# A change to a kernel

A Trainium2 kernel in Tile for eight cores. Each change is traced through the code before it is run; then its result is given, and at the end why.

## The inputs

From the reference program:

~~~python
kernel_name = 'mk_prb_d1_jaxref_r8_c9dc63'
_drawn_inputs = setup_float32
def setup_float32(seed: int=0):
    np.random.seed(seed)
    _w = jnp.asarray
    def _L0_attn_setup():
        import jax, jax.numpy as jnp
        import numpy as np
        HEADS = 16
        SCALE = 8.0
        EPS = 1e-12
        def _l2norm(t):
            n = jnp.sqrt(jnp.sum(t * t, axis=-1, keepdims=True))
            return t / jnp.maximum(n, EPS)
        key = jax.random.key(0)
        k0, k1, k2, k3, k4 = jax.random.split(key, 5)
        b, n, d = (1, 512, 128)
        w_scale = 1.0 / np.sqrt(d)
        return {'x': jax.random.normal(k0, (b, n, d), dtype=jnp.float32), 'Wq': jax.random.normal(k1, (d, d), dtype=jnp.float32) * w_scale, 'Wk': jax.random.normal(k2, (d, d), dtype=jnp.float32) * w_scale, 'Wv': jax.random.normal(k3, (d, d), dtype=jnp.float32) * w_scale, 'Wo': jax.random.normal(k4, (d, d), dtype=jnp.float32) * w_scale}
    _L0_attn_in = _L0_attn_setup()
    def _L0_ffn_setup():
        import jax, jax.numpy as jnp
        import numpy as np
        B, S, H, M, E, K = (4, 256, 128, 512, 8, 2)
        key = jax.random.key(0)
        ks = jax.random.split(key, 6)
        x = jax.random.normal(ks[0], (B, S, H), dtype=jnp.float32)
        Wr = jax.random.normal(ks[1], (E, H), dtype=jnp.float32) * (1.0 / np.sqrt(H))
        W1 = jax.random.normal(ks[2], (E, M, H), dtype=jnp.float32) * np.sqrt(2.0 / (H + M))
        b1 = jax.random.normal(ks[3], (E, M), dtype=jnp.float32) * 1e-06
        W2 = jax.random.normal(ks[4], (E, H, M), dtype=jnp.float32) * np.sqrt(2.0 / (H + M))
        b2 = jax.random.normal(ks[5], (E, H), dtype=jnp.float32) * 1e-06
        return {'x': x, 'Wr': Wr, 'W1': W1, 'b1': b1, 'W2': W2, 'b2': b2}
    _L0_ffn_in = _L0_ffn_setup()
    _d = {'L0_attn_x': _L0_attn_in['x'], 'L0_attn_Wq': _L0_attn_in['Wq'], 'L0_attn_Wk': _L0_attn_in['Wk'], 'L0_attn_Wv': _L0_attn_in['Wv'], 'L0_attn_Wo': _L0_attn_in['Wo'], 'L0_ffn_Wr': _L0_ffn_in['Wr'], 'L0_ffn_W1': _L0_ffn_in['W1'], 'L0_ffn_b1': _L0_ffn_in['b1'], 'L0_ffn_W2': _L0_ffn_in['W2'], 'L0_ffn_b2': _L0_ffn_in['b2']}
    _x0 = _d['L0_attn_x']
    _d['L0_attn_x'] = jax.random.normal(jax.random.fold_in(jax.random.key(0), 1), (16, 512, 128), dtype=_x0.dtype)
    del _x0
    return _d
def setup_float32(seed=0):
    import zlib
    import numpy as np
    out = dict(_drawn_inputs(seed))
    spreads = {}
    factors = {}
    for name, (base, spread) in spreads.items():
        noise = np.random.default_rng([zlib.crc32(name.encode()), seed]).standard_normal(out[name].shape)
        drawn = base * np.exp(spread * noise) if base else spread * noise
        out[name] = jnp.asarray(drawn.astype(out[name].dtype))
    for name, factor in factors.items():
        out[name] = (out[name] * factor).astype(out[name].dtype)
    return out
def setup_inputs():
    return {k: jnp.asarray(v).astype(jnp.bfloat16) for k, v in setup_float32(0).items()}
~~~

## The kernel

This version passes the check below. Lines that stand in the diff are not repeated here, as marked.

~~~python
# ... lines 1 to 13 stand in the diff
    return {"L0_attn_x": (("core_a", "core_b", "hbm"), None, None)}
def kernel(tc, ins, outs):
    nc = tc.nc
    x = ins["L0_attn_x"]
    W1, b1, W2, b2 = (ins["L0_ffn_" + n] for n in ("W1", "b1", "W2", "b2"))
    out = outs[0][:, :, :]
    with (
        tc.sbuf_pool(name="const", bufs=1) as cp,
        tc.sbuf_pool(name="work", bufs=2) as wp,
        tc.sbuf_pool(name="epool", bufs=5) as ep,
# ... lines 24 to 49 stand in the diff
        for i in range(2):
            nc.sync.dma_start_transpose(w1f[:, :, i * 2048:(i + 1) * 2048], W1r[i * 2048:(i + 1) * 2048])
            nc.sync.dma_start_transpose(w2f[:, :, i * 512:(i + 1) * 512], W2r[i * 512:(i + 1) * 512])
# ... lines 53 to 119 stand in the diff
        nc.scalar.copy(wall[:, 0:384], pw[:])
        stats(0)
        prs = []
        for i in range(2):
            pr = pu.tile([128, 2, 512], F32, name="pr", tag="u")
            for j in range(2):
                nc.tensor.matmul(pr[:, j, 0:384], lhsT=xT[:, i * 2 + j], rhs=wall[:, 0:384], start=True, stop=True)
            sq = wp.tile([128, 2, 256], F32, name="sq")
            nc.scalar.activation(sq[:], pr[:, :, 0:256], AF.Square)
            prs.append((pr, sq))
        def proj1(i):
            for j in range(2):
                t = 4 + i * 2 + j
# ... lines 133 to 250 stand in the diff
            for t in range(4):
                nc.tensor.transpose(pk[:, t], qk1[:, t, 128:256], ident[:])
# ... lines 253 to 296 stand in the diff
            nc.vector.reciprocal(gw[:, 0], gw[:, 0])
            nc.vector.tensor_tensor(gw[:, 1], gw[:, 1], gw[:, 0], op=ALU.mult)
            for k in range(2):
# ... lines 300 to 323 stand in the diff
                nc.tensor.transpose(pb[:, c], b1s[:, c * 128:(c + 1) * 128], ident[0:8, 0:8])
            nc.vector.tensor_copy(b1T[:], pb[:])
        def gate_T():
# ... lines 327 to 471 stand in the diff
~~~

## The check

Each version is built for the chip and then run in the instruction-level simulator with its race detector on. The run must end, and the outputs must be finite and agree with the reference within bounds. A version can fail by a data race, a semaphore race, a deadlock, NaN or inf, wrong values, a read of memory that it has not written, or a refusal by the build. The simulator fills memory that was never written with NaN and refuses most reads of bytes that still belong to an earlier tile. Tile gives a tile its slot at its first write; tiles of one tag take their slots in the order in which the code first writes them, while other ready work may be reordered; a deadlock over slots is found when the kernel is built.

## Change 1, to the kernel above

~~~diff
--- before.py
+++ after.py
@@ -1,13 +1,13 @@
 from concourse import mybir
 import concourse.bass as bass
 from concourse.masks import make_identity
-from concourse.kernels.custom_comms.mesh import tile_mesh_allgather_device
 BF = mybir.dt.bfloat16
 F32 = mybir.dt.float32
 U32 = mybir.dt.uint32
 AF = mybir.ActivationFunctionType
 ALU = mybir.AluOpType
 AX = mybir.AxisListType
+ET = mybir.EngineType
 CORES = [list(range(8))]
 CAP = 64
 def input_shard_spec():
@@ -24,26 +24,30 @@
         tc.psum_pool(name="pu", bufs=2) as pu,
         tc.psum_pool(name="pav", bufs=1) as pav,
         tc.psum_pool(name="pm", bufs=2) as pm,
-        tc.manual_schedule(engines={mybir.EngineType.PE, mybir.EngineType.Activation, mybir.EngineType.DVE}),
+        tc.manual_schedule(engines={ET.PE, ET.Activation, ET.DVE}),
     ):
-        x_sb = cp.tile([128, 8, 128], BF, name="x_sb")
-        xT = cp.tile([128, 8, 128], BF, name="xT")
-        w1T = cp.tile([128, 8, 4, 128], BF, name="w1T")
-        w2T = cp.tile([128, 4, 8, 128], BF, name="w2T")
-        wqkv = cp.tile([128, 3, 128], BF, name="wqkv")
-        wr = cp.tile([8, 128], BF, name="wr")
-        wo = cp.tile([128, 128], BF, name="wo")
-        b1s = cp.tile([8, 512], BF, name="b1s")
-        b2s = cp.tile([8, 128], BF, name="b2s")
+        def T(shape, dt, name):
+            return cp.tile(shape, dt, name=name)
+        x_sb = T([128, 8, 128], BF, "x_sb")
+        x2 = T([128, 4, 256], BF, "x2")
+        xT = T([128, 8, 128], BF, "xT")
+        w1T = T([128, 8, 4, 128], BF, "w1T")
+        w2T = T([128, 4, 8, 128], BF, "w2T")
+        wqkv = T([128, 3, 128], BF, "wqkv")
+        wr = T([8, 128], BF, "wr")
+        wo = T([128, 128], BF, "wo")
+        b1s = T([8, 512], BF, "b1s")
+        b2s = T([8, 128], BF, "b2s")
         xr = x.rearrange("b (t p) d -> p (b t) d", p=128)
         xTf = xT[:].rearrange("p t i -> p (t i)").unsqueeze(1)
-        for i, n in enumerate(("Wq", "Wk", "Wv")):
-            nc.scalar.dma_start(out=wqkv[:, i], in_=ins["L0_attn_" + n][:, :])
-        for b in range(2):
-            nc.sync.dma_start_transpose(xTf[:, :, b * 512:(b + 1) * 512], x[b])
-            nc.sync.dma_start(out=x_sb[:, b * 4:b * 4 + 4], in_=xr[:, b * 4:b * 4 + 4])
-            if b == 0:
-                nc.sync.dma_start(out=wr[:], in_=ins["L0_ffn_Wr"][:, :])
+        nc.scalar.dma_start(out=wqkv[:, 0], in_=ins["L0_attn_Wq"][:, :])
+        nc.scalar.dma_start(out=wqkv[:, 1], in_=ins["L0_attn_Wk"][:, :])
+        nc.sync.dma_start_transpose(xTf[:, :, 0:512], x[0])
+        nc.sync.dma_start(out=wqkv[:, 2], in_=ins["L0_attn_Wv"][:, :])
+        nc.sync.dma_start(out=x_sb[:, 0:4], in_=xr[:, 0:4])
+        nc.sync.dma_start_transpose(xTf[:, :, 512:1024], x[1])
+        nc.sync.dma_start(out=x_sb[:, 4:8], in_=xr[:, 4:8])
+        nc.sync.dma_start(out=wr[:], in_=ins["L0_ffn_Wr"][:, :])
         w1f = w1T[:].rearrange("p e c m -> p (e c m)").unsqueeze(1)
         w2f = w2T[:].rearrange("p c e h -> p c (e h)")
         W1r, W2r = W1.rearrange("e m h -> (e m) h"), W2.rearrange("e h m -> (e h) m")
@@ -53,67 +57,68 @@
         nc.sync.dma_start(out=b1s[:], in_=b1[:, :])
         nc.sync.dma_start(out=wo[:], in_=ins["L0_attn_Wo"][:, :])
         nc.sync.dma_start(out=b2s[:], in_=b2[:, :])
-        eps = cp.tile([128, 1], F32, name="eps")
+        nc.sync.dma_start(out=x2[:], in_=x.rearrange("b (t p k) d -> p (b t) (k d)", p=128, k=2))
+        eps = T([128, 1], F32, "eps")
         nc.gpsimd.memset(eps[:], 1e-5)
-        ident = cp.tile([128, 128], BF, name="ident")
+        ident = T([128, 128], BF, "ident")
         make_identity(nc, ident[:])
-        msk = cp.tile([128, 16], F32, name="msk")
+        msk = T([128, 16], F32, "msk")
         nc.gpsimd.memset(msk[:], 1.0)
         nc.gpsimd.affine_select(msk[:], msk[:], pattern=[[-8, 16]], compare_op=ALU.is_ge, fill=0.0, base=0, channel_multiplier=1)
         nc.gpsimd.affine_select(msk[:], msk[:], pattern=[[8, 16]], compare_op=ALU.is_ge, fill=0.0, base=7, channel_multiplier=-1)
-        va = cp.tile([128, 8, 16, 9], BF, name="va")
+        va = T([128, 8, 16, 9], BF, "va")
         for b in range(2):
             nc.gpsimd.memset(va[:, b * 4:b * 4 + 4, :, 8:9], 1.0)
-        tri = cp.tile([128, 128], BF, name="tri")
+        tri = T([128, 128], BF, "tri")
         nc.gpsimd.memset(tri[:], 1.0)
         nc.gpsimd.affine_select(tri[:], tri[:], pattern=[[1, 128]], compare_op=ALU.is_gt, fill=0.0, base=0, channel_multiplier=-1)
-        iota8 = cp.tile([128, 8], F32, name="iota8")
+        iota8 = T([128, 8], F32, "iota8")
         nc.gpsimd.iota(iota8[:], pattern=[[1, 8]], base=0, channel_multiplier=0, allow_small_or_imprecise_dtypes=True)
-        iotac = cp.tile([128, CAP, 8], BF, name="iotac")
-        nc.gpsimd.iota(iotac[:], pattern=[[1, CAP], [0, 8]], base=1, channel_multiplier=0, allow_small_or_imprecise_dtypes=True)
-        iota256 = cp.tile([128, 256], BF, name="iota256")
-        nc.gpsimd.iota(iota256[:], pattern=[[1, 256]], base=0, channel_multiplier=0, allow_small_or_imprecise_dtypes=True)
-        inf = cp.tile([128, 8, 8, 2], BF, name="inf")
+        iotac = T([128, CAP], BF, "iotac")
+        nc.gpsimd.iota(iotac[:], pattern=[[1, CAP]], base=1, channel_multiplier=0, allow_small_or_imprecise_dtypes=True)
+        iota256 = T([128, 256], BF, "iota256")
+        nc.gpsimd.iota(iota256[:], pattern=[[1, 2], [2, 128]], base=0, channel_multiplier=0, allow_small_or_imprecise_dtypes=True)
+        inf = T([128, 8, 8, 2], BF, "inf")
         for par in range(2):
             nc.gpsimd.iota(inf[:, par::2, :, 0], pattern=[[0, 4], [0, 8]], base=128 * par, channel_multiplier=1, allow_small_or_imprecise_dtypes=True)
-        wall = cp.tile([128, 400], BF, name="wall")
-        st = cp.tile([128, 8, 6], F32, name="st")
-        mv = cp.tile([128, 8, 2], F32, name="mv")
-        std = cp.tile([128, 8], F32, name="std")
-        stdx = cp.tile([128, 1], F32, name="stdx")
-        rstd = cp.tile([128, 8], F32, name="rstd")
-        fl = cp.tile([128, 8], F32, name="fl")
-        ss = cp.tile([128, 8, 32], F32, name="ss")
-        rin = cp.tile([128, 8, 32], F32, name="rin")
-        raw = cp.tile([128, 4, 384], F32, name="raw")
-        qx = cp.tile([128, 2, 16, 512], BF, name="qx")
-        qT = cp.tile([128, 2, 512], BF, name="qT")
-        kT = cp.tile([128, 2, 512], BF, name="kT")
-        lg = cp.tile([128, 8, 8], F32, name="lg")
-        b1T = cp.tile([128, 4, 8], F32, name="b1T")
-        cent = cp.tile([128, 128], BF, name="cent")
-        comb = cp.tile([128, 8, 4, 256], BF, name="comb")
-        y = cp.tile([128, 8, 4, 128], BF, name="y")
-        gT = cp.tile([8, 8, 128], BF, name="gT")
-        sinf = cp.tile([128, 8, 4, 2], F32, name="sinf")
-        xn = cp.tile([128, 8, 128], BF, name="xn")
-        disp = cp.tile([128, 8, CAP, 8], BF, name="disp")
-        xs = cp.tile([128, 8, 8, CAP], BF, name="xs")
-        o = cp.tile([128, 8, 16, 8], BF, name="o")
-        gateb = cp.tile([128, 8, 8], BF, name="gateb")
+        wall = T([128, 400], BF, "wall")
+        st = T([128, 8, 6], F32, "st")
+        mv = T([128, 8, 2], F32, "mv")
+        std = T([128, 4], F32, "std")
+        stdx = T([128, 1], F32, "stdx")
+        rstd = T([128, 8], F32, "rstd")
+        fl = T([128, 8], F32, "fl")
+        ss = T([128, 8, 33], F32, "ss")
+        rin = T([128, 8, 33], F32, "rin")
+        raw = T([128, 4, 384], F32, "raw")
+        qx = T([128, 2, 16, 512], BF, "qx")
+        qT = T([128, 2, 512], BF, "qT")
+        kT = T([128, 2, 512], BF, "kT")
+        lg = T([128, 8, 8], F32, "lg")
+        b1T = T([128, 4, 8], F32, "b1T")
+        cent = T([128, 128], BF, "cent")
+        comb = T([128, 8, 4, 256], BF, "comb")
+        y = T([128, 8, 4, 128], BF, "y")
+        gT = T([8, 4, 2, 128], BF, "gT")
+        sinf = T([128, 8, 4, 2], F32, "sinf")
+        xn = T([128, 8, 128], BF, "xn")
+        disp = T([128, 8, 8, CAP], BF, "disp")
+        xs = T([128, 8, 8, CAP], BF, "xs")
+        o = T([128, 8, 16, 8], BF, "o")
+        gateb = T([128, 8, 8], BF, "gateb")
+        own = [T([128, 256], BF, f"own{i}") for i in range(4)]
+        every = [T([128, 8, 256], BF, f"every{i}") for i in range(4)]
         def stats(b):
-            T = slice(b * 4, b * 4 + 4)
+            R = slice(b * 4, b * 4 + 4)
             for t in range(b * 4, b * 4 + 4):
                 nc.vector.bn_stats(st[:, t], x_sb[:, t])
             for t in range(b * 4, b * 4 + 4):
                 nc.vector.bn_aggr(mv[:, t], st[:, t])
-            nc.vector.tensor_scalar(fl[:, T], mv[:, T, 1], 1e-5, 1e-24, op0=ALU.add, op1=ALU.mult)
+            nc.vector.tensor_scalar(fl[:, R], mv[:, R, 1], 1e-5, 1e-24, op0=ALU.add, op1=ALU.mult)
         def floor(b):
-            T = slice(b * 4, b * 4 + 4)
-            nc.vector.tensor_tensor(ss[:, T], ss[:, T], fl[:, T].unsqueeze(2).to_broadcast([128, 4, 32]), op=ALU.max)
-        def v_evac(t, pr):
-            nc.scalar.activation(va[:, t, :, 0:8], pr.rearrange("p (h d) -> p h d", d=8), AF.Copy, scale=rstd[:, t:t + 1])
-        nc.scalar.activation(std[:, 0:1], eps[:], AF.Sqrt)
+            R = slice(b * 4, b * 4 + 4)
+            nc.vector.tensor_tensor(ss[:, R, 0:32], ss[:, R, 0:32], fl[:, R].unsqueeze(2).to_broadcast([128, 4, 32]), op=ALU.max)
+        nc.scalar.activation(stdx[:], eps[:], AF.Sqrt)
         nc.vector.tensor_scalar(cent[:], ident[:], -1.0 / 128.0, None, op0=ALU.add)
         pw = pm.tile([128, 384], F32, name="pw", tag="m")
         nc.tensor.matmul(pw[:], lhsT=cent[:], rhs=wqkv[:].rearrange("p a f -> p (a f)"), start=True, stop=True)
@@ -133,118 +138,112 @@
                 pr = pav.tile([128, 384], F32, name=f"prb{j}", tag=f"av{j}")
                 nc.tensor.matmul(pr[:], lhsT=xT[:, t], rhs=wall[:, 0:384], start=True, stop=True)
                 nc.scalar.copy(raw[:, t - 4], pr[:])
-        wrf = cp.tile([8, 128], F32, name="wrf")
-        wrm = cp.tile([8, 1], F32, name="wrm")
-        wrh = cp.tile([8, 2, 128], BF, name="wrh")
-        nc.vector.tensor_reduce(wrm[:], wr[:], op=ALU.add, axis=AX.X)
-        nc.vector.tensor_scalar(wrm[:], wrm[:], 1.0 / 128.0, None, op0=ALU.mult)
-        nc.vector.tensor_scalar(wrf[:], wr[:], wrm[:], None, op0=ALU.subtract)
-        nc.vector.tensor_copy(wrh[:, 0], wrf[:])
+        nc.scalar.activation(std[:], mv[:, 0:4, 1], AF.Sqrt, bias=eps[:])
         for i in range(2):
-            nc.vector.tensor_reduce(ss[:, 2 * i:2 * i + 2], prs[i][1][:].rearrange("p t (h d) -> p t h d", d=8), op=ALU.add, axis=AX.X)
+            nc.vector.tensor_reduce(ss[:, 2 * i:2 * i + 2, 0:32], prs[i][1][:].rearrange("p t (h d) -> p t h d", d=8), op=ALU.add, axis=AX.X)
         floor(0)
-        proj1(0)
-        nrm = cp.tile([128, 4, 32], F32, name="nrm")
-        nc.scalar.activation(nrm[:], ss[:, 0:4], AF.Sqrt)
-        nc.vector.tensor_tensor(wrh[:, 1], wrf[:], wrh[:, 0], op=ALU.subtract)
-        stats(1)
-        nc.scalar.activation(std[:], mv[:, :, 1], AF.Sqrt, bias=eps[:])
+        nrm = T([128, 4, 32], F32, "nrm")
+        nc.scalar.activation(nrm[:], ss[:, 0:4, 0:32], AF.Sqrt)
+        nc.vector.reciprocal(rstd[:, 0:4], std[:])
         nc.scalar.activation(stdx[:], eps[:], AF.Exp)
-        nc.vector.reciprocal(rin[:, 0:4], nrm[:])
+        nc.vector.reciprocal(rin[:, 0:4, 0:32], nrm[:])
         qk = wp.tile([128, 4, 256], BF, name="qk")
         for t in range(4):
             nc.vector.tensor_tensor(
                 qk[:, t].rearrange("p (h d) -> p h d", d=8),
                 prs[t // 2][0][:, t % 2, 0:256].rearrange("p (h d) -> p h d", d=8),
-                rin[:, t].unsqueeze(2).to_broadcast([128, 32, 8]), op=ALU.mult)
-        nc.vector.reciprocal(rstd[:], std[:])
-        proj1(1)
+                rin[:, t, 0:32].unsqueeze(2).to_broadcast([128, 32, 8]), op=ALU.mult)
+        proj1(0)
         for t in range(4):
-            v_evac(t, prs[t // 2][0][:, t % 2, 256:384])
+            nc.scalar.activation(va[:, t, :, 0:8], prs[t // 2][0][:, t % 2, 256:384].rearrange("p (h d) -> p h d", d=8), AF.Copy, scale=rstd[:, t:t + 1])
         pk = pm.tile([128, 4, 128], BF, name="pk", tag="m")
         pqq = pm.tile([128, 4, 128], BF, name="pqq", tag="m")
         for t in range(4):
             nc.tensor.transpose(pk[:, t], qk[:, t, 128:256], ident[:])
             nc.tensor.transpose(pqq[:, t], qk[:, t, 0:128], ident[:])
         nc.scalar.copy(kT[:, 0], pk[:].rearrange("p t i -> p (t i)"))
-        def q_mask(b, h):
-            nc.vector.tensor_scalar(qx[:, b, h], qT[:, b], msk[:, h:h + 1], None, op0=ALU.mult)
+        def masks(b, *hs):
+            for h in hs:
+                nc.vector.tensor_scalar(qx[:, b, h], qT[:, b], msk[:, h:h + 1], None, op0=ALU.mult)
         nc.vector.tensor_copy(qT[:, 0], pqq[:].rearrange("p t i -> p (t i)"))
-        for h in range(4):
-            q_mask(0, h)
+        masks(0, 0, 1, 2, 3)
+        proj1(1)
         def units():
-            r = []
-            for h in range(0, 16, 2):
-                r.append(([[(h + k, 2, 0), (h + k, 2, 1), (h + k, 2, 2), (h + k, 0, 0)] for k in range(2)],
-                          lambda E: E[:].rearrange("p g (n i) -> p g n i", n=4)[:, :, 2:4]))
-            for h in range(0, 16, 4):
-                r.append(([[(h + 2 * k, 1, 0), (h + 2 * k, 1, 1), (h + 2 * k + 1, 1, 0), (h + 2 * k + 1, 1, 1)] for k in range(2)],
-                          lambda E: E[:].rearrange("p g (n i) -> p g n i", n=4)[:, :, 1::2]))
-            for h in range(0, 16, 2):
-                r.append(([[(h + k, 3, j) for j in range(4)] for k in range(2)], lambda E: E[:, :, 384:512]))
+            dg = lambda h0, a: [(h0 + k, it, it) for k in range(4) for it in (a, a + 1)]
+            f1 = lambda h0: [(h0 + k, 1, 0) for k in range(8)]
+            f2 = [(h, it, jt) for h in range(16) for it, jt in ((2, 0), (2, 1), (3, 0), (3, 1), (3, 2))]
+            r = [dg(0, 0), dg(4, 0), f1(0), dg(8, 0), dg(12, 0), f1(8)]
+            ys = [f2[i * 8:i * 8 + 8] for i in range(10)]
+            xs_ = [dg(4 * i, 2) for i in range(4)]
+            for i in "xyyxyyyxyyxyyy":
+                r.append((xs_ if i == "x" else ys).pop(0))
             return r
         def qk_exp(b, unit):
-            halves, diag = unit
-            u = pu.tile([128, 2, 512], F32, name="u", tag="u")
-            for k in range(2):
-                for n, (h, it, jt) in enumerate(halves[k]):
-                    nc.tensor.matmul(u[:, k, n * 128:(n + 1) * 128], lhsT=kT[:, b, jt * 128:(jt + 1) * 128],
-                                     rhs=qx[:, b, h, it * 128:(it + 1) * 128], start=True, stop=True)
-            E = ep.tile([128, 2, 512], BF, name="E")
+            u = pu.tile([128, 8, 128], F32, name="u", tag="u")
+            for n, (h, it, jt) in enumerate(unit):
+                nc.tensor.matmul(u[:, n], lhsT=kT[:, b, jt * 128:(jt + 1) * 128], rhs=qx[:, b, h, it * 128:(it + 1) * 128], start=True, stop=True)
+            E = ep.tile([128, 8, 128], BF, name="E")
             nc.scalar.activation(E[:], u[:], AF.Exp, bias=-8.0, scale=8.0)
-            dv = diag(E)
-            nc.gpsimd.affine_select(dv, dv, pattern=[[0, n] for n in dv.shape[1:-1]] + [[1, 128]],
-                                    compare_op=ALU.is_ge, fill=0.0, base=0, channel_multiplier=-1)
+            if unit[0][1] == unit[0][2]:
+                nc.gpsimd.affine_select(E[:], E[:], pattern=[[0, 8], [1, 128]], compare_op=ALU.is_ge, fill=0.0, base=0, channel_multiplier=-1)
             return E
-        def av(b, unit, E, avt):
-            halves, _ = unit
-            for k in range(2):
-                for n, (h, it, jt) in enumerate(halves[k]):
-                    dst = avt[1][:, h] if it == 3 else avt[0][:, it, h]
-                    nc.tensor.matmul(dst, lhsT=E[:, k, n * 128:(n + 1) * 128], rhs=va[:, b * 4 + jt, h], start=(jt == 0), stop=(jt == it))
+        def av(b, un, E, avt):
+            for n, (h, it, jt) in enumerate(US[un]):
+                nc.tensor.matmul(avt[it // 2][:, it % 2, h], lhsT=E[:, n], rhs=va[:, b * 4 + jt, h],
+                                 start=(un in (0, 6) and n == 0), stop=(un in (5, 19) and n == 7))
+        US = units()
         def attn_loop(b, bg, first=None, tail=()):
-            avt = [pav.tile([128, 3, 16, 9], F32, name="avA", tag="av0"), pav.tile([128, 16, 9], F32, name="avB", tag="av1")]
-            us = units()
-            Es = {0: first or qk_exp(b, us[0])}
+            avt = [pav.tile([128, 2, 16, 9], F32, name=f"avt{i}", tag=f"av{i}") for i in range(2)]
+            Es = {0: first or qk_exp(b, US[0])}
             for n in range(20):
                 if n + 1 < 20:
-                    Es[n + 1] = qk_exp(b, us[n + 1])
+                    Es[n + 1] = qk_exp(b, US[n + 1])
                 for f in bg.get(n, ()):
                     f(avt) if f.__code__.co_argcount else f()
                 if n > 1:
-                    av(b, us[n - 2], Es.pop(n - 2), avt)
+                    av(b, n - 2, Es.pop(n - 2), avt)
             for n in (18, 19):
                 for f in tail[n - 18:n - 17]:
                     f()
-                av(b, us[n], Es.pop(n), avt)
+                av(b, n, Es.pop(n), avt)
             return avt
-        def attn_norm(b, its, avt):
-            for it in its:
-                a = avt[1][:] if it == 3 else avt[0][:, it]
-                rs = wp.tile([128, 16], F32, name="rs")
-                nc.vector.reciprocal(rs[:], a[:, :, 8])
-                nc.vector.tensor_tensor(o[:, b * 4 + it], a[:, :, 0:8], rs[:].unsqueeze(2).to_broadcast([128, 16, 8]), op=ALU.mult)
-        sq1 = cp.tile([128, 4, 256], F32, name="sq1")
-        qk1 = cp.tile([128, 4, 256], BF, name="qk1")
+        def attn_norm(b, tp, avt):
+            a = avt[tp]
+            rs = wp.tile([128, 2, 16], F32, name="rs")
+            nc.vector.reciprocal(rs[:], a[:, :, :, 8])
+            for k in range(2):
+                nc.vector.tensor_tensor(o[:, b * 4 + tp * 2 + k], a[:, k, :, 0:8], rs[:, k].unsqueeze(2).to_broadcast([128, 16, 8]), op=ALU.mult)
+        sq1 = T([128, 4, 256], F32, "sq1")
+        qk1 = T([128, 4, 256], BF, "qk1")
         def b1_square():
             for t in range(4):
                 nc.gpsimd.tensor_tensor(sq1[:, t], raw[:, t, 0:256], raw[:, t, 0:256], op=ALU.mult)
         def b1_reduce():
-            nc.vector.tensor_reduce(ss[:, 4:8], sq1[:].rearrange("p t (h d) -> p t h d", d=8), op=ALU.add, axis=AX.X)
+            nc.vector.tensor_reduce(ss[:, 4:8, 0:32], sq1[:].rearrange("p t (h d) -> p t h d", d=8), op=ALU.add, axis=AX.X)
+            nc.vector.tensor_scalar(ss[:, 4:8, 32], mv[:, 4:8, 1], 1e-5, None, op0=ALU.add)
             floor(1)
-        def b1_newton():
+        nops = []
+        def newton_ops():
             s, r = ss[:, 4:8], rin[:, 4:8]
-            h, t1 = (wp.tile([128, 4, 32], F32, name=n) for n in ("nh", "nt"))
-            nc.vector.tensor_scalar(r.bitcast(U32), s.bitcast(U32), 1, None, op0=ALU.logical_shift_right)
-            nc.vector.tensor_scalar(r.bitcast(U32), r.bitcast(U32), -1.0, float(0x5F3759DF), op0=ALU.mult, op1=ALU.add)
+            h, t1 = (wp.tile([128, 4, 33], F32, name=n) for n in ("nh", "nt"))
+            nops.append(lambda: nc.vector.tensor_scalar(r.bitcast(U32), s.bitcast(U32), 1, None, op0=ALU.logical_shift_right))
+            nops.append(lambda: nc.vector.tensor_scalar(r.bitcast(U32), r.bitcast(U32), -1.0, float(0x5F3759DF), op0=ALU.mult, op1=ALU.add))
             for _ in range(3):
-                nc.vector.tensor_tensor(t1[:], r, r, op=ALU.mult)
-                nc.vector.scalar_tensor_tensor(h[:], s, -0.5, t1[:], op0=ALU.mult, op1=ALU.mult)
-                nc.vector.scalar_tensor_tensor(r, h[:], 1.5, r, op0=ALU.add, op1=ALU.mult)
+                nops.append(lambda: nc.vector.tensor_tensor(t1[:], r, r, op=ALU.mult))
+                nops.append(lambda: nc.vector.scalar_tensor_tensor(h[:], s, -0.5, t1[:], op0=ALU.mult, op1=ALU.mult))
+                nops.append(lambda: nc.vector.scalar_tensor_tensor(r, h[:], 1.5, r, op0=ALU.add, op1=ALU.mult))
+            nops.append(lambda: nc.vector.tensor_copy(rstd[:, 4:8], rin[:, 4:8, 32]))
+        def newton():
+            if not nops:
+                newton_ops()
+            nops.pop(0)()
         def b1_scale():
             for t in range(4):
                 nc.gpsimd.tensor_tensor(qk1[:, t].rearrange("p (h d) -> p h d", d=8), raw[:, t, 0:256].rearrange("p (h d) -> p h d", d=8),
-                                        rin[:, 4 + t].unsqueeze(2).to_broadcast([128, 32, 8]), op=ALU.mult)
+                                        rin[:, 4 + t, 0:32].unsqueeze(2).to_broadcast([128, 32, 8]), op=ALU.mult)
+        def b1_v():
+            for t in range(4):
+                nc.gpsimd.tensor_scalar(va[:, 4 + t, :, 0:8], raw[:, t, 256:384].rearrange("p (h d) -> p h d", d=8), rstd[:, 4 + t:5 + t], None, op0=ALU.mult)
         def b1_xpose():
             pk = pm.tile([128, 4, 128], BF, name="pk", tag="m")
             pqq = pm.tile([128, 4, 128], BF, name="pqq", tag="m")
@@ -253,44 +252,49 @@
                 nc.tensor.transpose(pqq[:, t], qk1[:, t, 0:128], ident[:])
             nc.vector.tensor_copy(kT[:, 1], pk[:].rearrange("p t i -> p (t i)"))
             nc.vector.tensor_copy(qT[:, 1], pqq[:].rearrange("p t i -> p (t i)"))
-        def masks(b, *hs):
-            for h in hs:
-                q_mask(b, h)
-        def b1_v():
-            for t in range(4):
-                nc.gpsimd.tensor_scalar(va[:, 4 + t, :, 0:8], raw[:, t, 256:384].rearrange("p (h d) -> p h d", d=8), rstd[:, 4 + t:5 + t], None, op0=ALU.mult)
+        wrf = T([8, 128], F32, "wrf")
+        wrm = T([8, 1], F32, "wrm")
+        wrh = T([8, 2, 128], BF, "wrh")
         def router_w():
+            nc.vector.tensor_reduce(wrm[:], wr[:], op=ALU.add, axis=AX.X)
+            nc.vector.tensor_scalar(wrm[:], wrm[:], 1.0 / 128.0, None, op0=ALU.mult)
+            nc.vector.tensor_scalar(wrf[:], wr[:], wrm[:], None, op0=ALU.subtract)
+            nc.vector.tensor_copy(wrh[:, 0], wrf[:])
+            nc.vector.tensor_tensor(wrh[:, 1], wrf[:], wrh[:, 0], op=ALU.subtract)
+        def router_wT():
             pwr = pm.tile([128, 2, 8], BF, name="pwr", tag="m")
             for i in range(2):
                 nc.tensor.transpose(pwr[:, i], wrh[:, i], ident[0:8, 0:8])
             nc.vector.tensor_copy(wall[:, 384:400], pwr[:].rearrange("p a e -> p (a e)"))
-        mx = cp.tile([128, 8, 8], F32, name="mx")
-        ix = cp.tile([128, 8, 8], U32, name="ix")
-        ixf = cp.tile([128, 8, 2], F32, name="ixf")
-        gw = cp.tile([128, 2, 8], F32, name="gw")
-        ohs = [cp.tile([128, 8, 8], F32, name=f"oh{k}") for k in range(2)]
-        ohb = cp.tile([128, 8, 8], BF, name="ohb")
-        pos1 = cp.tile([128, 8, 8], BF, name="pos1")
+        mx = T([128, 8, 8], F32, "mx")
+        ix = T([128, 8, 8], U32, "ix")
+        ixf = T([128, 8, 2], F32, "ixf")
+        gw = T([128, 2, 8], F32, "gw")
+        ohs = [T([128, 8, 8], F32, f"oh{k}") for k in range(2)]
+        ohb = T([128, 8, 8], BF, "ohb")
+        pos1 = T([128, 8, 8], BF, "pos1")
         def router_logits():
             pl = pm.tile([128, 8, 16], F32, name="pl", tag="m")
             for t in range(8):
                 nc.tensor.matmul(pl[:, t], lhsT=xT[:, t], rhs=wall[:, 384:400], start=True, stop=True)
             nc.vector.tensor_reduce(lg[:], pl[:].rearrange("p t (a e) -> p t e a", a=2), op=ALU.add, axis=AX.X)
-            nc.vector.tensor_tensor(lg[:], lg[:], rstd[:].unsqueeze(2).to_broadcast([128, 8, 8]), op=ALU.mult)
+        def router_top():
             for t in range(8):
                 nc.vector.max(mx[:, t], lg[:, t])
             for t in range(8):
                 nc.vector.max_index(ix[:, t], mx[:, t], lg[:, t])
+            nc.vector.tensor_copy(ixf[:], ix[:, :, 0:2])
             nc.vector.tensor_tensor(gw[:, 1], mx[:, :, 1], mx[:, :, 0], op=ALU.subtract)
-        def router_pos():
-            nc.vector.tensor_copy(ixf[:], ix[:, :, 0:2])
             for k in range(2):
                 nc.vector.tensor_tensor(ohs[k][:], iota8[:].unsqueeze(1).to_broadcast([128, 8, 8]), ixf[:, :, k:k + 1].to_broadcast([128, 8, 8]), op=ALU.is_equal)
             nc.vector.tensor_tensor(ohb[:], ohs[0][:], ohs[1][:], op=ALU.add)
-            ppos = pm.tile([128, 8, 8], F32, name="ppos", tag="m")
-            nc.tensor.matmul(ppos[:].rearrange("p t e -> p (t e)"), lhsT=tri[:], rhs=ohb[:].rearrange("p t e -> p (t e)"), start=True, stop=True)
-            nc.vector.scalar_tensor_tensor(pos1[:], ppos[:], 1.0, ohb[:], op0=ALU.add, op1=ALU.mult)
+        pps = []
+        def router_pos():
+            pps.append(pm.tile([128, 8, 8], F32, name="ppos", tag="m"))
+            nc.tensor.matmul(pps[0][:].rearrange("p t e -> p (t e)"), lhsT=tri[:], rhs=ohb[:].rearrange("p t e -> p (t e)"), start=True, stop=True)
+            nc.vector.scalar_tensor_tensor(pos1[:], pps[0][:], 1.0, ohb[:], op0=ALU.add, op1=ALU.mult)
         def router_exp():
+            nc.vector.tensor_tensor(gw[:, 1], gw[:, 1], rstd[:], op=ALU.mult)
             nc.scalar.activation(gw[:, 1], gw[:, 1], AF.Exp)
         def router_gate():
             nc.vector.tensor_scalar(gw[:, 0], gw[:, 1], 1.0, None, op0=ALU.add)
@@ -300,24 +304,27 @@
                 nc.vector.tensor_tensor(ohs[k][:], ohs[k][:], gw[:, k].unsqueeze(2).to_broadcast([128, 8, 8]), op=ALU.mult)
             nc.vector.tensor_tensor(gateb[:], ohs[0][:], ohs[1][:], op=ALU.add)
             nc.vector.tensor_copy(inf[:, :, :, 1], gateb[:])
-        def xn_all():
-            for t in range(8):
+        def xn_some(*ts):
+            for t in ts:
                 nc.gpsimd.tensor_scalar(xn[:, t], x_sb[:, t], mv[:, t, 0:1], rstd[:, t:t + 1], op0=ALU.subtract, op1=ALU.mult)
         pds = {}
         def disp_build(t):
-            nc.vector.tensor_tensor(disp[:, t], iotac[:], pos1[:, t].unsqueeze(1).to_broadcast([128, CAP, 8]), op=ALU.is_equal)
+            nc.vector.tensor_tensor(disp[:, t], iotac[:].unsqueeze(1).to_broadcast([128, 8, CAP]), pos1[:, t].unsqueeze(2).to_broadcast([128, 8, CAP]), op=ALU.is_equal)
         def disp_mm(t):
-            pds[t] = pm.tile([128, CAP, 8], F32, name="pd", tag="m")
-            nc.tensor.matmul(pds[t][:].rearrange("p c e -> p (c e)"), lhsT=xn[:, t], rhs=disp[:, t].rearrange("p c e -> p (c e)"), start=True, stop=True)
+            pds[t] = pm.tile([128, 8, CAP], F32, name="pd", tag="m")
+            nc.tensor.matmul(pds[t][:].rearrange("p e c -> p (e c)"), lhsT=xn[:, t], rhs=disp[:, t].rearrange("p e c -> p (e c)"), start=True, stop=True)
         def disp_evac(t):
-            nc.vector.tensor_copy(xs[:, :, t], pds.pop(t)[:].rearrange("p c e -> p e c"))
-        def info():
-            pi = pm.tile([128, 8, 4, 2], F32, name="pi", tag="m")
-            for par in range(2):
-                for e in range(8):
-                    for tp in range(4):
-                        nc.tensor.matmul(pi[64 * par:64 * par + 64, e, tp], lhsT=disp[:, 2 * tp + par, :, e], rhs=inf[:, 2 * tp + par, e], start=True, stop=True, tile_position=(0, 64 * par))
-            nc.vector.tensor_copy(sinf[:], pi[:])
+            nc.vector.tensor_copy(xs[:, :, t], pds.pop(t)[:])
+        pis = []
+        def info(par, half):
+            if not pis:
+                pis.append(pm.tile([128, 8, 4, 2], F32, name="pi", tag="m"))
+            pi = pis[0]
+            for e in range(4 * half, 4 * half + 4):
+                for tp in range(4):
+                    nc.tensor.matmul(pi[64 * par:64 * par + 64, e, tp], lhsT=disp[:, 2 * tp + par, e], rhs=inf[:, 2 * tp + par, e], start=True, stop=True, tile_position=(0, 64 * par))
+            if (par, half) == (1, 1):
+                nc.vector.tensor_copy(sinf[:], pi[:])
         def b1_bias():
             pb = pm.tile([128, 4, 8], BF, name="pb", tag="m")
             for c in range(4):
@@ -327,145 +334,111 @@
             pg = pm.tile([8, 8, 128], BF, name="pg", tag="m")
             for t in range(8):
                 nc.tensor.transpose(pg[:, t], gateb[:, t], ident[:])
-            nc.vector.tensor_copy(gT[:], pg[:])
-        def comb_build(tp):
-            for e in range(8):
+            for k in range(2):
+                nc.vector.tensor_copy(gT[:, :, k].rearrange("e t (a q) -> e t a q", a=2), pg[:].rearrange("e (t a) (q k) -> e t a q k", a=2, k=2)[:, :, :, :, k])
+        def comb_build(tp, *es):
+            for e in es or range(8):
                 nc.vector.tensor_scalar(comb[:, e, tp], iota256[:], sinf[:, e, tp, 0:1], None, op0=ALU.is_equal)
-        hbs = {}
+        hbs, pys = {}, {}
         def up(e, cc):
             if cc == 0:
                 hbs[e] = wp.tile([128, 4, 512], BF, name="hb", bufs=3)
             u = pu.tile([128, 2, 512], F32, name="u2", tag="u")
             for ci in range(2):
-                c = cc * 2 + ci
-                nc.tensor.matmul(u[:, ci], lhsT=w1T[:, e, c], rhs=xs[:, e].rearrange("p t c -> p (t c)"), start=True, stop=True)
+                nc.tensor.matmul(u[:, ci], lhsT=w1T[:, e, cc * 2 + ci], rhs=xs[:, e].rearrange("p t c -> p (t c)"), start=True, stop=True)
             for ci in range(2):
                 c = cc * 2 + ci
                 nc.scalar.activation(hbs[e][:, c], u[:, ci], AF.Gelu, bias=b1T[:, c, e:e + 1])
-        pys = {}
         def down(e, half):
             if half == 0:
                 pys[e] = pm.tile([128, 4, 128], F32, name="py", tag="m")
-            py, hb = pys[e], hbs[e]
             for tp in (2 * half, 2 * half + 1):
                 for c in range(4):
-                    nc.tensor.matmul(py[:, tp], lhsT=hb[:, c, tp * 128:(tp + 1) * 128], rhs=w2T[:, c, e], start=(c == 0), stop=(c == 3))
+                    nc.tensor.matmul(pys[e][:, tp], lhsT=hbs[e][:, c, tp * 128:(tp + 1) * 128], rhs=w2T[:, c, e], start=(c == 0), stop=(c == 3))
             if half == 1:
-                nc.vector.tensor_tensor(y[:, e], py[:], sinf[:, e, :, 1:2].to_broadcast([128, 4, 128]), op=ALU.mult)
-        def combine(pf, i, t):
-            nc.tensor.matmul(pf[:, i], lhsT=gT[:, t], rhs=b2s[:], start=(i == 0), stop=False)
+                nc.vector.tensor_tensor(y[:, e], pys[e][:], sinf[:, e, :, 1:2].to_broadcast([128, 4, 128]), op=ALU.mult)
+        oTs, pfs = {}, {}
+        def o_xpose(g, pool, tag):
+            po = pool.tile([128, 2, 128], BF, name="po", tag=tag)
+            for i in range(2):
+                nc.tensor.transpose(po[:, i], o[:, 2 * g + i].rearrange("p h d -> p (h d)"), ident[:])
+            oTs[g] = wp.tile([128, 2, 128], BF, name="oT")
+            for k in range(2):
+                nc.vector.tensor_copy(oTs[g][:, k].rearrange("f (a q) -> f a q", a=2), po[:].rearrange("f a (q k) -> f a q k", k=2)[:, :, :, k])
+        def combine(g, k):
+            if k == 0:
+                pfs[g] = pm.tile([128, 2, 128], F32, name="pf", tag="m")
+            nc.tensor.matmul(pfs[g][:, k], lhsT=gT[:, g, k], rhs=b2s[:], start=(k == 0), stop=False)
             for e in range(8):
-                nc.tensor.matmul(pf[:, i], lhsT=comb[:, e, t // 2, (t % 2) * 128:(t % 2) * 128 + 128], rhs=y[:, e, t // 2], start=False, stop=False)
-        def o_xpose(b, its, pool, tag):
-            po = pool.tile([128, len(its), 128], BF, name="po", tag=tag)
-            for i, it in enumerate(its):
-                nc.tensor.transpose(po[:, i], o[:, b * 4 + it].rearrange("p h d -> p (h d)"), ident[:])
-            oT = wp.tile([128, len(its), 128], BF, name="oT")
-            nc.vector.tensor_copy(oT[:], po[:])
-            return oT
-        def wo_mm(pf, i, oT):
-            nc.tensor.matmul(pf[:, i], lhsT=oT[:, i], rhs=wo[:], start=False, stop=(i == pf.shape[1] - 1))
-        def add_x(pf, b, its, own):
-            n = len(its)
-            nc.vector.tensor_tensor(own[:], pf[:].rearrange("p t d -> p (t d)"), x_sb[:, b * 4 + its[0]:b * 4 + its[0] + n].rearrange("p t d -> p (t d)"), op=ALU.add)
-        def send(k):
-            b, its = pieces[k]
-            cc.remote_dma_broadcast_einops(every[k][:], own[k][:], remote_sem=cc.sems[k], repeat="R p f -> S p R f")
-            cc.wait_inc(cc.sems[k], 16, acquire=[every[k][:]])
-            ov = out.rearrange("(r b) (t p) d -> b t p r d", b=2, p=128)[b]
-            for i, it in enumerate(its):
-                nc.sync.dma_start(out=ov[it], in_=every[k][:].rearrange("p r (t d) -> p t r d", d=128)[:, i])
-        pieces = [(0, (0, 1, 2, 3)), (1, (0, 1, 2)), (1, (3,))]
-        own = [cp.tile([128, len(p[1]) * 128], BF, name=f"own{i}") for i, p in enumerate(pieces)]
-        every = [cp.tile([128, 8, len(p[1]) * 128], BF, name=f"every{i}") for i, p in enumerate(pieces)]
+                nc.tensor.matmul(pfs[g][:, k], lhsT=comb[:, e, g, k * 128:(k + 1) * 128], rhs=y[:, e, g], start=False, stop=False)
+        def finish(g):
+            for k in range(2):
+                nc.tensor.matmul(pfs[g][:, k], lhsT=oTs[g][:, k], rhs=wo[:], start=False, stop=(k == 1))
+            nc.vector.tensor_tensor(own[g][:], pfs[g][:].rearrange("p k d -> p (k d)"), x2[:, g], op=ALU.add)
+            cc.remote_dma_broadcast_einops(every[g][:], own[g][:], remote_sem=cc.sems[g], repeat="R p f -> S p R f")
+            cc.wait_inc(cc.sems[g], 16, acquire=[every[g][:]])
+            nc.sync.dma_start(out=out.rearrange("(r b) (t p k) d -> b t p r (k d)", b=2, p=128, k=2)[g // 2][g % 2], in_=every[g][:])
         P = lambda f, *a: (lambda: f(*a))
         bg0 = {
-            0: [b1_square, xn_all, P(masks, 0, 4, 5, 6, 7), router_w],
-            1: [P(masks, 0, 8, 9, 10, 11), router_logits],
-            2: [P(masks, 0, 12, 13, 14, 15), router_pos],
-            3: [router_exp, b1_bias, P(disp_build, 0)],
-            4: [P(disp_build, 1)],
-            5: [P(disp_mm, 0), b1_reduce],
-            6: [P(disp_mm, 1), P(disp_evac, 0), P(disp_build, 2)],
-            7: [P(disp_mm, 2), P(disp_evac, 1), P(disp_build, 3)],
-            8: [P(disp_mm, 3), P(disp_evac, 2), P(disp_build, 4)],
-            9: [P(disp_mm, 4), P(disp_evac, 3), P(disp_build, 5)],
-            10: [P(disp_mm, 5), P(disp_evac, 4), P(disp_build, 6)],
-            11: [P(disp_mm, 6), P(disp_evac, 5), P(disp_build, 7)],
-            12: [P(disp_mm, 7), P(disp_evac, 6)],
-            13: [P(disp_evac, 7), router_gate],
-            14: [b1_newton, b1_scale, b1_v],
-            15: [info],
-            17: [gate_T],
-            18: [P(comb_build, 0)],
+            0: [b1_square, P(xn_some, 0, 1, 2, 3), P(masks, 0, 4, 5, 6, 7), router_w],
+            1: [P(masks, 0, 8, 9, 10, 11), router_wT, P(stats, 1)],
+            2: [P(masks, 0, 12, 13, 14, 15), router_logits],
+            3: [router_top, b1_reduce],
+            4: [newton, b1_bias],
+            5: [router_pos, newton, P(disp_build, 0)],
+            6: [newton, P(disp_build, 1), newton],
+            7: [P(disp_mm, 0), P(disp_build, 2), newton],
+            8: [P(disp_mm, 1), P(disp_evac, 0), newton, P(disp_build, 3), newton],
+            9: [P(disp_mm, 2), P(disp_evac, 1), newton, P(disp_build, 4), newton],
+            10: [P(disp_mm, 3), P(disp_evac, 2), newton, P(disp_build, 5), newton],
+            11: [P(disp_evac, 3), newton, P(xn_some, 4, 5, 6, 7), P(disp_build, 6)],
+            12: [router_exp, P(disp_build, 7), P(disp_mm, 4)],
+            13: [P(disp_mm, 5), P(disp_evac, 4), router_gate],
+            14: [P(disp_mm, 6), P(disp_evac, 5), b1_scale],
+            15: [P(disp_mm, 7), P(disp_evac, 6), b1_v],
+            16: [P(info, 0, 0), P(disp_evac, 7)],
+            17: [P(info, 0, 1)],
+            18: [P(info, 1, 0)],
+            19: [P(info, 1, 1)],
         }
         avt0 = attn_loop(0, bg0, tail=(P(up, 0, 0), P(up, 0, 1)))
-        attn_norm(0, range(4), avt0)
-        for k in range(3):
-            nc.vector.tensor_copy(every[k][:, 0, 0:1], (o[:, 3, 15, 7:8], w1T[:, 7, 3, 127:128], w2T[:, 3, 7, 127:128])[k])
+        for tp in range(2):
+            attn_norm(0, tp, avt0)
+        for k in range(4):
+            nc.vector.tensor_copy(every[k][:, 0, 0:1], (o[:, 3, 15, 7:8], o[:, 3, 15, 7:8], w1T[:, 7, 3, 127:128], w2T[:, 3, 7, 127:128])[k])
         first1 = None
-        for e in range(1, 9):
-            if e == 8:
-                first1 = qk_exp(1, units()[0])
-                down(7, 0)
-                down(7, 1)
-                break
-            for cc2 in range(2):
-                up(e, cc2)
-                down(e - 1, cc2)
+        for e in range(1, 8):
+            for c2 in range(2):
+                up(e, c2)
+                down(e - 1, c2)
             if e == 1:
                 b1_xpose()
+            if e == 2:
+                gate_T()
             if e >= 2:
                 masks(1, *range((e - 2) * 3, min(16, (e - 2) * 3 + 3)))
-            if e in (3, 5):
-                comb_build((e - 1) // 2)
-        oTs = {}
-        pf0 = []
-        def fin0_a():
-            pf0.append(pm.tile([128, 4, 128], F32, name="pf", tag="m"))
-        def fin0_end():
-            for i in range(4):
-                wo_mm(pf0[0], i, oTs[0])
-            add_x(pf0[0], *pieces[0], own[0])
-            send(0)
-        def fin0_o():
-            oTs[0] = o_xpose(0, (0, 1, 2, 3), pm, "m")
-        pf1 = []
-        def fin1_a():
-            pf1.append(pm.tile([128, 3, 128], F32, name="pf", tag="m"))
-            pf1.append(pm.tile([128, 1, 128], F32, name="pf", tag="m"))
-        def norm1(avt):
-            attn_norm(1, (0, 1, 2), avt)
-        def fin1_o():
-            oTs[1] = o_xpose(1, (0, 1, 2), pav, "av0")
-        def fin1_end():
-            for i in range(3):
-                wo_mm(pf1[0], i, oTs[1])
-            add_x(pf1[0], *pieces[1], own[1])
-            send(1)
-        def comb_at(lst, k, i, t):
-            return lambda: combine(lst[k], i, t)
-        bg1 = {
-            0: [fin0_o, P(comb_build, 3), lambda: masks(1, 15)],
-            1: [fin0_a, comb_at(pf0, 0, 0, 0)],
-            2: [comb_at(pf0, 0, 1, 1)],
-            3: [comb_at(pf0, 0, 2, 2)],
-            4: [comb_at(pf0, 0, 3, 3)],
-            5: [fin0_end],
-            7: [fin1_a, comb_at(pf1, 0, 0, 4)],
-            9: [comb_at(pf1, 0, 1, 5)],
-            10: [comb_at(pf1, 0, 2, 6)],
-            12: [comb_at(pf1, 1, 0, 7)],
-            14: [norm1],
-            15: [fin1_o],
-            16: [fin1_end],
-        }
-        cce = tc.collective(replica_groups=CORES, shared_outs=[t[:] for t in every], sems=3)
-        cc = cce.__enter__()
-        avt1 = attn_loop(1, bg1, first=first1)
-        attn_norm(1, (3,), avt1)
-        oT2 = o_xpose(1, (3,), pav, "av0")
-        wo_mm(pf1[1], 0, oT2)
-        add_x(pf1[1], *pieces[2], own[2])
-        send(2)
-        cce.__exit__(None, None, None)
+            if e >= 3:
+                comb_build((e - 3) // 2, *range(4 * ((e - 3) % 2), 4 * ((e - 3) % 2) + 4))
+        first1 = qk_exp(1, US[0])
+        down(7, 0)
+        down(7, 1)
+        with tc.collective(replica_groups=CORES, shared_outs=[t[:] for t in every], sems=4) as cc:
+            bg1 = {
+                0: [P(o_xpose, 0, pm, "m"), P(comb_build, 2, 4, 5, 6, 7)],
+                1: [P(combine, 0, 0), P(comb_build, 3)],
+                2: [P(combine, 0, 1), P(masks, 1, 15)],
+                3: [P(finish, 0), P(o_xpose, 1, pm, "m")],
+                4: [P(combine, 1, 0)],
+                5: [P(combine, 1, 1)],
+                6: [P(finish, 1)],
+                8: [P(combine, 2, 0), lambda a: attn_norm(1, 0, a)],
+                9: [P(o_xpose, 2, pav, "av0")],
+                10: [P(combine, 2, 1)],
+                11: [P(finish, 2)],
+                13: [P(combine, 3, 0)],
+                15: [P(combine, 3, 1)],
+            }
+            avt1 = attn_loop(1, bg1, first=first1)
+            attn_norm(1, 1, avt1)
+            o_xpose(3, pav, "av0")
+            finish(3)
~~~

### Trace

1. Hunks in order.
- The unused import goes and `ET` is added.
- Const tiles go through helper `T`, and `x2` is added. Input DMAs are respread over the sync and scalar queues.
- `iotac` becomes [128, CAP]; `iota256` counts even values, then odd ones.
- `std` shrinks to 4 columns, `ss`/`rin` widen to 33, `disp` becomes expert-major, `gT` is [8,4,2,128], and there are four `own`/`every` tiles.
- The batch-0 prologue is reordered.
- `units`, `qk_exp` and `av` are regrouped into 20 units of 8 blocks, with one start per PSUM bank (`av0`, `av1`).
- Newton is split into 12 steps. Router, dispatch and `info` are rescheduled over tag `m`.
- The output goes in four pieces with four semaphores.

2. Const renames. `std` is written by `nc.scalar.activation(std[:], mv[:, 0:4, 1], ...)` after `stats(0)` and is read by the reciprocal into `rstd[:, 0:4]`. The first Sqrt goes to `stdx` from `eps`. Writers precede readers.

3. Newton steps. The `bg0` calls number 1 (n=4), 1, 2, 1, 2, 2, 2, 1 (n=11), which is 12. The list holds 2 + 3·3 + 1 = 12. The last copies `rin[:, 4:8, 32]` into `rstd[:, 4:8]`. Column 32 of `ss` is written in `b1_reduce` at n=3. `xn_some(4..7)` and `router_exp` follow the last step, so `rstd` is complete for both.

4. Unit list. "xyyxyyyxyyxyyy" has 4 x and 10 y; `f2` has 16·5 = 80 entries, ten units of 8. With the first six the total is 20, matching `range(20)`. Every (it, jt) pair with jt ≤ it occurs once per head. Diagonal units hold only it = jt, so selecting on `unit[0]` is sound.

5. PSUM accumulation. Can a group lose its sum under a single start? `avt[0]` takes units 0 to 5, with start at unit 0, n=0; `avt[1]` takes units 6 to 19, with start at unit 6. Each tile is 2·16·9·4 = 1152 bytes, inside one 2 KiB bank. The Trainium skill (PSUM page) says a first matmul clears the bits of the whole bank over its quadrants, and that later ones overwrite where the bit is clear and add where it is set. Output covers 128 partitions. Thus each column's first visit overwrites and later visits add. Closed by `start=(un in (0, 6) and n == 0)`.

6. Tag `m`, two slots, under fixed engine order. pwr, pl, pb and ppos are each drained before the second tile after them starts. pd0 starts at n=7 and pd1 at n=8, where pd0 is evacuated; pd2 starts at n=9 in the freed slot. pd7 starts at n=15, pd6 is evacuated at n=15, and pi starts at n=16 in pd6's slot; pd7 is evacuated right after. pi drains at n=19. py0 and py1 follow, and `b1_xpose` takes two slots after `down(0, 1)`. In `bg1`, pf0 starts at n=1 and ends at n=3, before po of group 1. pf2 spans n=8 to 11 alone, since po of group 2 uses `av0`. No cycle is visible.

7. `av0` in batch 1. Unit 5's `av` runs at n=7; `attn_norm(1, 0, a)` runs at n=8 and `o_xpose(2, pav, "av0")` at n=9. The normalisation reads a finished accumulation, and the transpose's tile starts after those reads.

8. `qx` for batch 0: are the masked queries written before each unit multiplies by them? Before the loop stands `masks(0, 0, 1, 2, 3)`. In `attn_loop`, `Es[0]` uses unit 0, `dg(0, 0)`, heads 0..3: written.

9. Trip n=0. The order in the body is `Es[n + 1] = qk_exp(b, US[n + 1])` first and `for f in bg.get(n, ())` second. So `qk_exp(0, US[1])` is traced before `bg0[0]`. `US[1]` is `dg(4, 0)` = `[(h0 + k, it, it) for k in range(4) for it in (a, a + 1)]`, heads 4, 5, 6, 7 with it 0 and 1. Its matmul reads `rhs=qx[:, b, h, it * 128:(it + 1) * 128]`, that is `qx[:, 0, 4..7, 0:256]`. The only batch-0 writer of those heads is `P(masks, 0, 4, 5, 6, 7)` in `bg0[0]`, later in the same trip.

10. Does reordering save it? Tile derives dependencies from the traced order, so this read followed by a write is a write-after-read: the mask write waits for the matmul. PE, Activation and DVE are also manually scheduled. `qx` is a const tile with no memset. It has its slot from heads 0..3, but the bytes of heads 4..7 have had no writer.

11. Did the former grouping need those heads so early? Its unit 1 was heads 2 and 3, and unit 2 (heads 4, 5) was emitted at n=1, after `bg0[0]`. The new grouping takes four heads per diagonal unit and moves that need forward by one trip.

12. Other trips. Unit 2, `f1(0)`, heads 0..7, is emitted at n=1 after `bg0[0]`. Unit 3, heads 8..11, at n=2 follows the masks of n=1. Unit 4, heads 12..15, at n=3 follows those of n=2. The last unit, 19, at n=18 has all heads. Batch 1 has heads 0..15 masked in the expert loop by e=7, before `first1`. Only unit 1 of batch 0 is short.

13. Tail. `x2`, `own`, `gT` and `oT` all use rows p·2+k within a tile of 256, consistent with the even-then-odd `iota256` and the output rearrangement. Each `cc.sems[g]` serves one piece and one wait of 16.

14. Forecast. The unwritten `qx` heads 4..7 are met on every schedule, early in the batch-0 loop, ahead of any communication. The simulator's fill there is NaN; the first event is the read of never-written memory. No build refusal or deadlock was found ahead of it. Failure by uninitialised read is expected, with NaN as the alternative label.

Verdict before the run: it reads memory that it has not written, or goes out of bounds (chance of passing: 4 in 100).

### Result

The version read memory that it had not written, or went out of bounds.

~~~text
concourse.bass_interp.WorkerFailure: Worker process crashed during simulation: 1 (exit code 1), 2 (exit code 1), 3 (exit code 1), 4 (exit code 1), 5 (exit code 1), 6 (exit code 1), 7 (exit code 1), 8 (exit code 1)
Worker 1 raised RuntimeError: Attempt to read data for sbuf tensor qx_176 (id: 35) accessed memory that's uninitialized
(The other workers' errors are in this exception's `raised`, and on stderr.)
~~~

## Why change 1 failed

Another version passed the same check. Against the failing version:

~~~diff
--- before.py
+++ after.py
@@ -195,6 +195,8 @@
         def attn_loop(b, bg, first=None, tail=()):
             avt = [pav.tile([128, 2, 16, 9], F32, name=f"avt{i}", tag=f"av{i}") for i in range(2)]
             Es = {0: first or qk_exp(b, US[0])}
+            if first is None:
+                masks(0, 4, 5, 6, 7)
             for n in range(20):
                 if n + 1 < 20:
                     Es[n + 1] = qk_exp(b, US[n + 1])
@@ -380,9 +382,9 @@
             nc.sync.dma_start(out=out.rearrange("(r b) (t p k) d -> b t p r (k d)", b=2, p=128, k=2)[g // 2][g % 2], in_=every[g][:])
         P = lambda f, *a: (lambda: f(*a))
         bg0 = {
-            0: [b1_square, P(xn_some, 0, 1, 2, 3), P(masks, 0, 4, 5, 6, 7), router_w],
-            1: [P(masks, 0, 8, 9, 10, 11), router_wT, P(stats, 1)],
-            2: [P(masks, 0, 12, 13, 14, 15), router_logits],
+            0: [b1_square, P(xn_some, 0, 1, 2, 3), P(masks, 0, 8, 9, 10, 11), router_w],
+            1: [P(masks, 0, 12, 13, 14, 15), router_wT, P(stats, 1)],
+            2: [router_logits],
             3: [router_top, b1_reduce],
             4: [newton, b1_bias],
             5: [router_pos, newton, P(disp_build, 0)],
@@ -426,7 +428,7 @@
             bg1 = {
                 0: [P(o_xpose, 0, pm, "m"), P(comb_build, 2, 4, 5, 6, 7)],
                 1: [P(combine, 0, 0), P(comb_build, 3)],
-                2: [P(combine, 0, 1), P(masks, 1, 15)],
+                2: [P(combine, 0, 1)],
                 3: [P(finish, 0), P(o_xpose, 1, pm, "m")],
                 4: [P(combine, 1, 0)],
                 5: [P(combine, 1, 1)],
~~~

In `attn_loop`, trip n=0 runs `Es[n + 1] = qk_exp(b, US[n + 1])` before `for f in bg.get(n, ())`. For batch 0, `US[1]` is `dg(4, 0)`, so its matmuls read `qx[:, 0, 4..7, 0:256]`. By then only `masks(0, 0, 1, 2, 3)` has run. The writer of heads 4 to 7, `P(masks, 0, 4, 5, 6, 7)`, stands in `bg0[0]`, later in the same trip. The message names the tensor (`qx_176`) but prints no index. Unit 1 follows by elimination: `qx` is read only in `qk_exp`, and the heads of every other unit are masked in the code before that unit is emitted.

The deciding rule is the check's: a matmul's read of unwritten memory is refused. That the write comes later is plain from the code order. In the kernel before the change unit 1 needed only heads 2 and 3, so the same trip order was harmless.

The repair writes `masks(0, 4, 5, 6, 7)` after unit 0 and before the loop, guarded by `if first is None`, and moves heads 8..11 and 12..15 one trip earlier. This cures the order; the first hunk alone would suffice for unit 1. The last hunk drops `masks(1, 15)` from `bg1[2]`, which only rewrote a head already masked at e=7, and has no part in the fault.

The output on the chip would be harmed too: nothing has written those bytes, so the diagonal-block scores of heads 4 to 7 for query tiles 0 and 1 would be computed from whatever was there (not run).

The trace in hindsight. The forecast was right, by the real cause. Step 9 decided it, by placing `qk_exp(0, US[1])` ahead of `bg0[0]`; step 10 shut off rescue by reordering, and step 11 showed why the old grouping was safe.

Step 6 is false in one place: "`py0` and `py1` follow, and `b1_xpose` takes two slots after `down(0, 1)`". In the expert loop e=1 runs `down(0, 0)`, `down(0, 1)` and then `b1_xpose`; `py1` first appears in `down(1, 0)` at e=2. The order is py0, pk, pqq, py1. The Newton count of 12, 80 entries, 1152 bytes and the heads by e=7 recount correctly.

The result does not test step 13; the other version's pass supports it.

To carry over. When work units are regrouped in a software-pipelined loop, list for each unit the slices it reads and check that their writer is traced before the prefetch of that unit, including the trip where the prefetch precedes the background work.
